# A change to a kernel

A Trainium2 kernel in raw Bass. Each change is traced through the code before it is run; then its result is given, and at the end why.

## The inputs

From the reference program:

~~~python
kernel_name = 'mk_flamingo_gated_d1_seqx_r8_4a287d'
~~~

The reference program's inputs, by name, type and shape:

~~~text
x: float32 [8, 128, 256]
ctx_2048: float32 [8, 128, 256]
g_xattn: float32 [1]
g_ffn: float32 [1]
L0_xattn_ssm_kernel: float32 [16, 256]
L0_xattn_D: float32 [16]
L0_ffn_gating_w: float32 [256, 8]
L0_ffn_w1: float32 [8, 256, 1024]
L0_ffn_b1: float32 [8, 1024]
L0_ffn_w2: float32 [8, 1024, 256]
L0_ffn_b2: float32 [8, 256]
~~~

## The kernel

This version passes the check below. Parts that the changes do not touch are left out, as marked.

~~~python
from contextlib import ExitStack
import concourse.bass as bass
from concourse import mybir
F32 = mybir.dt.float32
F32R = mybir.dt.float32r
F16 = mybir.dt.float16
BF16 = mybir.dt.bfloat16
I32 = mybir.dt.int32
U32 = mybir.dt.uint32
ALU = mybir.AluOpType
ACT = mybir.ActivationFunctionType
AX_X = mybir.AxisListType.X
P = 128
HEAD_DIM = 8
TOP_K = 2
LN_EPS = 1e-5
NORM_EPS = 1e-8
OUT_OF_BOUNDS = 8192.0
def wait_for(engine, semaphore, value):
    if not isinstance(value, int) or value > 0:
        engine.wait_ge(semaphore, value)
def build_gated_block(nc, x, ctx, g_xattn, g_ffn, ssm_kernel, D_skip, gating_w, w1, b1, w2, b2, out):
    B, S, DM = x.shape
    H, L = ssm_kernel.shape
    E, _, HID = w1.shape
    HALVES = DM // P
    T = B * S
    CAP = -(-T * TOP_K * 5 // (E * 4))
    SLOTS = E * CAP
    TILES = SLOTS // P
    PAIRS = E // 2
    TPP = TILES // PAIRS
    CH = HID // P
    KVW = B * HEAD_DIM * HEAD_DIM
    HEAD_RING = 4
    KV_RING = 2
    SKEW = 2
    PROD_RING = 4
    HEAD_LOOPS = H // HEAD_RING
    GB = B // 2
    ENDS = 4
    EB = B // ENDS
    assert S == P and H * HEAD_DIM == P and L == DM and HALVES == 2 and KVW == 512
    assert 2 * CAP == TPP * P and TPP == 5 and CH == 8
    ROW = P + L
    skewed = nc.dram_tensor("skewed_kernels", (H, P * (ROW + 1)), F32, kind="Internal").ap()
    tokens_dram = nc.dram_tensor("tokens_dram", (T, DM), F32, kind="Internal").ap()
    picks_dram = nc.dram_tensor("picks_dram", (TOP_K * T, DM), F32, kind="Internal").ap()
    with ExitStack() as stack:
        def sb(name, shape, dt=F32):
            return stack.enter_context(nc.sbuf_tensor(name, shape, dt))
        def ps(name, shape, dt=F32):
            return stack.enter_context(nc.psum_tensor(name, shape, dt))
        def sem(name):
            return stack.enter_context(nc.semaphore(name))
        x_sb = sb("x_sb", [P, B, DM])
        ctx_sb = sb("ctx_sb", [P, B, DM])
        xn_sb = sb("xn_sb", [P, B, DM])
        ctxT = sb("ctxT", [P, HALVES, B, P])
        qT = sb("qT", [P, HALVES, B, P])
        attnT = sb("attnT", [P, HALVES, B, P])
# ... lines 62 to 64 left out
        kv_space = sb("kv_space", [P, KV_RING * HALVES * KVW])
        kv = [kv_space[:, i * HALVES * KVW:(i + 1) * HALVES * KVW].rearrange("p (k c) -> p k c", k=HALVES)
              for i in range(KV_RING)]
        prod = [sb(f"prod{i}", [P, KVW]) for i in range(PROD_RING)]
        xnT = [kv_space[:, i * GB * S:(i + 1) * GB * S] for i in range(HALVES)]
        logitsT = sb("logitsT", [E, GB * S])
        ident = sb("ident", [P, P])
        gate_sb = sb("gate_sb", [P, HALVES, E])
        bias_rows = sb("bias_rows", [E * (CH + HALVES), P])
        biasT = sb("biasT", [P, E * (CH + HALVES)])
        gates2 = sb("gates2", [P, 2])
        tanh2 = sb("tanh2", [P, 2])
        stats = sb("stats", [P, B, 6])
        moments = sb("moments", [P, B, 2])
        rstd = sb("rstd", [P, B])
        minus_half = sb("minus_half", [P, B])
        neg_mean = sb("neg_mean", [P, B])
        shift = sb("shift", [P, GB])
        NR = TOP_K * B
        POOL_HOTS = 4
        expert_iota = sb("expert_iota", [P, E])
# ... lines 86 to 88 left out
        before = sb("before", [P, P], BF16)
        ones = sb("ones", [P, P], BF16)
        logits = sb("logits", [P, B, E])
        small = sb("small", [P, 4, B])
# ... lines 93 to 108 left out
        tile_ids = sb("tile_ids", [P, NR, TILES], F16)
        col_hot = sb("col_hot", [P, NR, P], F16)
# ... lines 111 to 119 left out
        in_hi = [sb(f"in_hi{a}", [P, HALVES, CAP], F32R) for a in range(2)]
        in_lo = [sb(f"in_lo{a}", [P, HALVES, CAP], F32R) for a in range(2)]
        hid = [sb(f"hid{i}", [P, CAP]) for i in range(2)]
        HR = 4
        hid_hi = [sb(f"hid_hi{i}", [P, CAP], F32R) for i in range(HR)]
        hid_lo = [sb(f"hid_lo{i}", [P, CAP], F32R) for i in range(HR)]
        outT = qT[:].rearrange("p k b c -> p (k b c)")[:, 0:HALVES * 2 * CAP].rearrange("p (k s) -> p k s", k=HALVES)
# ... lines 127 to 129 left out
        bank = [ps(f"bank{i}", [P, 512]) for i in range(8)]
        conv_bank = bank[0:4]
        turn_bank = bank[4:6]
        misc_bank = bank[6]
        pos_bank = bank[7]
        up_bank = bank[0:2]
        down_bank = [bank[2:4], bank[4:6]]
        back_bank = bank[6]
# ... lines 138 to 140 left out
        x_loaded = [sem(f"x_loaded{q}") for q in range(2)]
# ... lines 142 to 146 left out
        consts_made = sem("consts_made")
        dve_step = sem("dve_step")
        pool_step = sem("pool_step")
        act_step = sem("act_step")
        turned = sem("turned")
        turn_out = sem("turn_out")
        variance_ready = sem("variance_ready")
        rstd_ready = sem("rstd_ready")
        shift_ready = sem("shift_ready")
        q_ready = sem("q_ready")
        kv_ready = sem("kv_ready")
        kv_used = sem("kv_used")
        conv_ready = sem("conv_ready")
        conv_used = sem("conv_used")
        multiplied = sem("multiplied")
        summed = sem("summed")
        back_turned = sem("back_turned")
        x2_ready = sem("x2_ready")
        xn_ready = [sem(f"xn_ready{q}") for q in range(2)]
        xn_stored = sem("xn_stored")
        xn_turned = sem("xn_turned")
        xnT_ready = sem("xnT_ready")
        gated = sem("gated")
        logitsT_ready = sem("logitsT_ready")
        logits_turned = sem("logits_turned")
        tanh_ready = sem("tanh_ready")
        shifted = sem("shifted")
        exp_ready = sem("exp_ready")
# ... lines 175 to 206 left out
        def row_bank(t, alone):
            return turn_in if alone and t % 2 else back_bank
        INPUTS_AT = (2, 6)
        SPLITS_AT = 2
        PIECES = 4
        PW = HALVES * HID // PIECES
        def w1_block(t, k, c):
            return t[:, k * HID + c * P:k * HID + (c + 1) * P]
        def w2_block(t, c, m):
            return t[:, c * DM + m * P:c * DM + (m + 1) * P]
# ... lines 217 to 228 left out
            def skew(n):
                heads = slice(SKEW * n, SKEW * (n + 1))
                dst = bass.AP(skewed.tensor, SKEW * n * P * (ROW + 1),
                              [[P * (ROW + 1), SKEW], [ROW + 1, P], [1, ROW]])
                sp.dma_start(dst, kern_sb[heads, :].unsqueeze(1).broadcast_to([SKEW, P, ROW])
                             ).then_inc(kern_in_dram[n], 16)
            def load_toeplitz(j, ring):
                for i in range(HEAD_RING):
                    if not ring and i % SKEW == 0:
                        sp.wait_ge(kern_in_dram[i // SKEW], 16)
                    if ring:
                        sp.wait_ge(kv_used, HEAD_RING * (j - 1) + i + 1)
                    src = skewed[bass.ds(HEAD_RING * j + i, 1), 0:P * ROW].rearrange("a (m l) -> (a m) l", m=P)
                    sp.dma_start(toep[i][:], src[:, P:P + L]).then_inc(toep_loaded[i], 16)
# ... lines 243 to 254 left out
            def load_weights(g, a):
                n = 2 * g + a
                sp.dma_start(w_raw[a][0][:].rearrange("p (k h) -> p k h", k=HALVES),
                             w1[bass.ds(n, 1)].rearrange("e (k p) h -> p (e k) h", p=P)
                             ).then_inc(w_loaded[a][0], 16)
                sp.dma_start(w_raw[a][1][:].rearrange("p (c d) -> p c d", c=CH),
                             w2[bass.ds(n, 1)].rearrange("e (c p) d -> p (e c) d", p=P)
                             ).then_inc(w_loaded[a][1], 16)
# ... lines 263 to 295 left out
        def _(pool):
            nc.gpsimd.memset(ident[:], 0.0).then_inc(pool_step, 1)
            nc.gpsimd.memset(ones[:], 1.0).then_inc(pool_step, 1)
            pool.wait_ge(pool_step, 2)
            nc.gpsimd.affine_select(out=ident[:], in_=ident[:], pattern=[[-1, P]], compare_op=ALU.not_equal,
                                    fill=1.0, base=0, channel_multiplier=1).then_inc(consts_made, 1)
            nc.gpsimd.affine_select(out=before[:], in_=ones[:], pattern=[[1, P]], compare_op=ALU.is_gt,
                                    fill=0.0, base=0, channel_multiplier=-1).then_inc(consts_made, 1)
            nc.gpsimd.iota(expert_iota[:], [[1, E]], base=0, channel_multiplier=0,
                           allow_small_or_imprecise_dtypes=True).then_inc(consts_made, 1)
            nc.gpsimd.iota(tile_iota[:], [[1, TILES]], base=0, channel_multiplier=0,
                           allow_small_or_imprecise_dtypes=True).then_inc(consts_made, 1)
            nc.gpsimd.iota(col_iota[:], [[1, P]], base=0, channel_multiplier=0,
                           allow_small_or_imprecise_dtypes=True).then_inc(consts_made, 1)
            nc.gpsimd.iota(item_id[:], [[S, B], [T, TOP_K]], base=1, channel_multiplier=1,
                           allow_small_or_imprecise_dtypes=True).then_inc(consts_made, 1)
            nc.gpsimd.memset(minus_half[:], -0.5).then_inc(pool_step, 1)
            nc.gpsimd.memset(zeros[:], 0.0).then_inc(zeroed, 1)
            def make_kv(j, first):
                for i in range(HEAD_RING):
                    h = HEAD_RING * j + i
                    if not first or i >= KV_RING:
                        pool.wait_ge(kv_used, h - KV_RING + 1)
                    for half in range(HALVES):
                        c = ctxT[:, half, :, bass.ds(HEAD_DIM * h, HEAD_DIM)]
                        shape = [P, B, HEAD_DIM, HEAD_DIM]
                        nc.gpsimd.tensor_tensor(
                            kv[i % KV_RING][:, half, :].rearrange("p (b j i) -> p b j i", b=B, j=HEAD_DIM),
                            c.unsqueeze(3).broadcast_to(shape), c.unsqueeze(2).broadcast_to(shape),
                            ALU.mult).then_inc(kv_ready, 1)
            def inverse_deviation(count):
                pool.wait_ge(variance_ready, count)
                group = slice(GB * ((count - 1) % 2), GB * ((count - 1) % 2 + 1))
                nc.gpsimd.tensor_tensor(rstd[:, group], rstd[:, group], minus_half[:, group], ALU.pow
                                        ).then_inc(rstd_ready, 1)
# ... lines 331 to 337 left out
            def w2_piece(n, a, q):
                pool.wait_ge(w_hi_ready, 2 * PIECES * n + PIECES + q + 1)
                cols = slice(q * PW, (q + 1) * PW)
                nc.gpsimd.tensor_tensor(w_lo[a][1][:, cols], w_raw[a][1][:, cols],
                                        w_hi[a][1][:, cols].bitcast(F32), ALU.subtract).then_inc(w2_lo_ready, 1)
            last_token = nc.gpsimd.to_reg(T - 1)
            last_pick = nc.gpsimd.to_reg(TOP_K * T - 1)
            def gather(g, tiles):
                for t in tiles:
                    nc.gpsimd.indirect_dma_start(
                        gathered[:, t, :], None, tokens_dram,
                        bass.IndirectOffsetOnAxis(ap=source_row[:, TPP * g + t:TPP * g + t + 1], axis=0),
                        bounds_check=last_token, oob_is_err=False).then_inc(gather_a if t < 3 else gather_b, 16)
            def scatter(g, t):
                pool.wait_ge(row_ready, TPP * g + t + 1)
                nc.gpsimd.indirect_dma_start(
                    picks_dram, bass.IndirectOffsetOnAxis(ap=target_row[:, TPP * g + t:TPP * g + t + 1], axis=0),
                    rows[:, t, :], None,
                    bounds_check=last_pick, oob_is_err=False).then_inc(scattered, 16)
            for q in range(PIECES):
                w2_piece(0, 0, q)
            inverse_deviation(3)
            pool.wait_ge(rstd_ready, 3)
            nc.gpsimd.tensor_tensor(shift[:], neg_mean[:, 0:GB], rstd[:, 0:GB], ALU.mult).then_inc(shift_ready, 1)
            inverse_deviation(4)
            pool.wait_ge(slot_col_ready, 1)
            for r in range(NR - POOL_HOTS, NR):
                nc.gpsimd.tensor_scalar(col_hot[:, r, :], col_iota[:], slot_col[:, r // TOP_K, r % TOP_K:r % TOP_K + 1], None,
                                        ALU.is_equal).then_inc(pool_hots, 1)
            pool.wait_ge(xn_stored, 16 * 2)
            pool.wait_ge(rows_known, 2)
            gather(0, range(TPP))
            pool.wait_ge(picks_zeroed, 16 * TOP_K)
            for g in range(PAIRS):
                for q in range(PIECES):
# ... lines 373 to 375 left out
                if g < PAIRS - 1:
                    pool.wait_ge(in_turned, HALVES * (2 * g + 2))
                    gather(g + 1, range(TPP))
                for q in range(PIECES):
# ... lines 380 to 386 left out
        def _(pe):
            def turn(use, src, half, b0):
                wait_for(pe, turn_out, use - 1)
                for q in range(4):
                    b = b0 + q
                    last = pe.transpose(turn_bank[use % 2][:, q * P:(q + 1) * P],
                                        src[:, b, half * P:(half + 1) * P], ident[:])
                last.then_inc(turned, 1)
            pe.wait_ge(consts_made, 1)
            use = 0
            for b0 in (0, GB):
                pe.wait_ge(ctx_loaded[b0 // GB], 16)
                for half in range(HALVES):
                    turn(use, ctx_sb, half, b0)
                    use += 1
            for b0 in (0, GB):
                pe.wait_ge(q_ready, b0 + GB)
                for half in range(HALVES):
                    turn(use, xn_sb, half, b0)
                    use += 1
            pe.wait_ge(consts_loaded, 16 * 5)
            NB = E * (CH + HALVES)
            pe.transpose(misc_bank[:, 0:NB], bias_rows[:], ident[0:NB, 0:NB]).then_inc(turned, 1)
            def convolve(j, first):
                for i in range(HEAD_RING):
                    h = HEAD_RING * j + i
                    pe.wait_ge(toep_loaded[i], 16 * (j + 1))
                    pe.wait_ge(kv_ready, HALVES * (h + 1))
                    y0, y1 = conv_bank[2 * (i % 2)], conv_bank[2 * (i % 2) + 1]
                    k = kv[i % KV_RING]
                    if not first or i >= 2:
                        pe.wait_ge(conv_used, HALVES * (h - 1))
                    pe.matmul(y0[:], toep[i][:, 0:P], k[:, 0, :], start=True, stop=True).then_inc(conv_ready, 1)
                    pe.matmul(y1[:], toep[i][:, P:L], k[:, 0, :], start=True, stop=False)
                    pe.matmul(y1[:], toep[i][:, 0:P], k[:, 1, :], start=False, stop=True).then_inc(kv_used, 1)
            convolve(0, True)
            with pe.Fori(1, HEAD_LOOPS) as j:
                convolve(j, False)
            pe.wait_ge(summed, HALVES * H)
            for b in range(B):
                for half in range(HALVES):
                    last = pe.transpose(conv_bank[b // 2][:, (b % 2) * DM + half * P:(b % 2) * DM + (half + 1) * P],
                                        attnT[:, half, b, :], ident[:])
                last.then_inc(back_turned, 1)
            pe.wait_ge(turn_out, 8)
            for q in range(2):
                pe.wait_ge(xn_ready[q], GB)
                for half in range(HALVES):
                    if q == 1:
                        pe.wait_ge(xnT_ready, half + 1)
                    for b in range(GB):
                        last = pe.transpose(turn_bank[half][:, b * S:(b + 1) * S],
                                            xn_sb[:, q * GB + b, half * P:(half + 1) * P], ident[:])
                    last.then_inc(xn_turned, 1)
                for half in range(HALVES):
                    pe.wait_ge(xnT_ready, HALVES * q + half + 1)
                    last = pe.matmul(pos_bank[0:E, :], gate_sb[:, half, :], xnT[half],
                                     start=(half == 0), stop=(half == HALVES - 1))
                last.then_inc(gated, 1)
                pe.wait_ge(logitsT_ready, q + 1)
                for b in range(GB):
                    col = 256 + (q * GB + b) * E
                    last = pe.transpose(misc_bank[:, col:col + E], logitsT[:, b * S:(b + 1) * S], ident[0:E, 0:E])
            last.then_inc(logits_turned, 1)
            pe.wait_ge(taken_ready, 1)
            flat = taken[:].rearrange("p b e -> p (b e)")
            for b in range(B - 1):
# ... lines 454 to 459 left out
            for r in range(NR):
                if r < NR - POOL_HOTS:
                    pe.wait_ge(dve_hots, r + 1)
                else:
                    pe.wait_ge(pool_hots, r - (NR - POOL_HOTS) + 1)
                last = pe.matmul(misc_bank[:, 128:128 + TILES], col_hot[:, r, :], tile_ids[:, r, :],
                                 start=(r == 0), stop=(r == NR - 1))
            last.then_inc(table_ready, 1)
            def inputs(g, a, half):
                if half == 0:
                    pe.wait_ge(gather_a, 16 * 3 * (g + 1))
                    if a == 1:
                        pe.wait_ge(gather_b, 16 * 2 * (g + 1))
                wait_for(pe, in_lo_ready, HALVES * (2 * g + a))
                if half == 1:
                    wait_for(pe, row_ready, TPP * g - 3)
                if a == 0:
                    pieces = [(0, 0, P, 0), (1, 0, P, P), (2, 0, P // 2, 2 * P)]
                else:
                    pieces = [(3, 0, P, P // 2), (4, 0, P, P // 2 + P), (2, P // 2, P, 0)]
                for t, p0, p1, col in pieces:
                    last = pe.transpose(in_bank[half][:, col:col + p1 - p0],
                                        gathered[p0:p1, t, half * P:(half + 1) * P], ident[p0:p1, p0:p1])
                last.then_inc(in_turned, 1)
# ... lines 484 to 509 left out
            def back(g, t, alone=False):
                if t == 0:
                    pe.wait_ge(outT_ready, 2 * g + 1)
                if t == 2:
                    pe.wait_ge(outT_ready, 2 * g + 2)
                if t == 2 and not alone:
                    pe.wait_ge(in_lo_ready, HALVES * (2 * g + 4))
                wait_for(pe, row_ready, TPP * g + t - (1 if alone else 0))
                for half in range(HALVES):
                    last = pe.transpose(row_bank(t, alone)[:, half * P:(half + 1) * P],
                                        outT[:, half, t * P:(t + 1) * P], ident[:])
                last.then_inc(out_turned, 1)
            def pair(g, first, last):
                for a in range(2):
                    n = 2 * g + a
                    for c in range(CH):
                        up(n, a, c)
                        if c >= 2:
                            down(n, a, c - 2)
                        elif a == 1 or not first:
                            down(n - 1, 1 - a, c + CH - 2)
                        if a == 0 and not first and 3 <= c < 6:
                            back(g - 1, c - 1)
                        if a == 1 and 3 <= c < 5:
                            back(g, c - 3)
                        if c == INPUTS_AT[a] and not (last and a == 1):
                            for half in range(HALVES):
                                inputs(g + a, 1 - a, half)
            pe.wait_ge(rows_known, 2)
            inputs(0, 0, 0)
            inputs(0, 0, 1)
            pair(0, True, False)
            with pe.Fori(1, PAIRS - 1) as g:
# ... lines 543 to 549 left out
        def _(act):
            for use in range(8):
                dst, half, b0 = (ctxT if use < 4 else qT), use % 2, GB * (use // 2 % 2)
                act.wait_ge(turned, use + 1)
                nc.scalar.copy(dst[:, half, b0:b0 + GB, :].rearrange("p b c -> p (b c)"),
                               turn_bank[use % 2][:]).then_inc(turn_out, 1)
            act.wait_ge(consts_loaded, 16 * 5)
            nc.scalar.activation(tanh2[:], gates2[:], ACT.Tanh).then_inc(tanh_ready, 1)
            act.wait_ge(turned, 9)
            nc.scalar.copy(biasT[:], misc_bank[:, 0:E * (CH + HALVES)]).then_inc(act_step, 1)
            def split(g, a, piece):
                m, q = piece // PIECES, piece % PIECES
                n = 2 * g + a
                if q == 0:
                    act.wait_ge(w_loaded[a][m], 16 * (g + 1))
                    if m == 0:
                        wait_for(act, up_done, CH * (n - 1))
                    else:
                        wait_for(act, down_done, CH * (n - 1))
                cols = slice(q * PW, (q + 1) * PW)
                nc.scalar.copy(w_hi[a][m][:, cols], w_raw[a][m][:, cols]).then_inc(w_hi_ready, 1)
            def input_high(g, a, half):
                n2 = 2 * (2 * g + a) + half
                act.wait_ge(in_turned, n2 + 1)
                if half == 0:
                    wait_for(act, up_done, CH * (2 * g + a - 1))
                nc.scalar.copy(in_hi[a][:, half, :], in_bank[half][:, 0:CAP]).then_inc(in_hi_ready, 1)
            def hidden(n, c):
                act.wait_ge(up_done, CH * n + c + 1)
                wait_for(act, hid_lo_ready, CH * n + c - 1)
                nc.scalar.activation(hid[c % 2][:], up_bank[c % 2][:, 0:CAP], ACT.Relu,
                                     bias=biasT[:, bass.ds(CH * n + c, 1)]).then_inc(hid_ready, 1)
            def output(n, a, g):
                act.wait_ge(down_done, CH * (n + 1))
                wait_for(act, out_turned, TPP * g)
                for m in range(HALVES):
                    last = nc.scalar.activation(outT[:, m, a * CAP:(a + 1) * CAP], down_bank[a][m][:, 0:CAP],
                                                ACT.Identity, bias=biasT[:, bass.ds(E * CH + HALVES * n + m, 1)])
                last.then_inc(outT_ready, 1)
            for piece in range(2 * PIECES):
                split(0, 0, piece)
            act.wait_ge(shift_ready, 1)
            for b in range(GB):
                nc.scalar.activation(xn_sb[:, b, :], x_sb[:, b, :], ACT.Identity, bias=shift[:, b:b + 1],
                                     scale=rstd[:, b:b + 1]).then_inc(xn_ready[0], 1)
            for q in range(2):
                for half in range(HALVES):
                    act.wait_ge(xn_turned, HALVES * q + half + 1)
                    if q == 1:
                        act.wait_ge(gated, 1)
                    nc.scalar.copy(xnT[half], turn_bank[half][:]).then_inc(xnT_ready, 1)
                act.wait_ge(gated, q + 1)
                nc.scalar.copy(logitsT[:], pos_bank[0:E, :]).then_inc(logitsT_ready, 1)
            act.wait_ge(shifted, 1)
            nc.scalar.activation(probs[:], logits[:], ACT.Exp).then_inc(exp_ready, 1)
            act.wait_ge(act_step, 1)
            input_high(0, 0, 0)
            input_high(0, 0, 1)
            def pair(g, first, last):
                for a in range(2):
                    n = 2 * g + a
                    for c in range(CH):
                        hidden(n, c)
                        if c == 1 and (a == 1 or not first):
                            output(n - 1, 1 - a, g if a == 1 else g - 1)
                        if c >= 1 and not (last and a == 1):
                            g2, a2 = (g, 1) if a == 0 else (g + 1, 0)
                            if c == INPUTS_AT[a]:
                                for half in range(HALVES):
                                    input_high(g2, a2, half)
                            if 0 <= c - SPLITS_AT < PIECES:
                                split(g2, a2, 2 * (c - SPLITS_AT))
                                split(g2, a2, 2 * (c - SPLITS_AT) + 1)
# ... lines 623 to 628 left out
        def _(dve):
            steps = [0]
            def step(ins):
                steps[0] += 1
                ins.then_inc(dve_step, 1)
                dve.wait_ge(dve_step, steps[0])
            step(nc.vector.memset(kern_sb[:, 0:P], 0.0))
            dve.wait_ge(kern_loaded, 32)
            nc.vector.tensor_tensor(kern_sb[:, P:P + 1], kern_sb[:, P:P + 1], D_sb[:], ALU.add
                                    ).then_inc(kern_padded, 1)
            def statistics(group):
                for b in group:
                    last = nc.vector.bn_stats(stats[:, b, :], x_sb[:, b, :])
                step(last)
                for b in group:
                    last = nc.vector.bn_aggr(moments[:, b, :], stats[:, b, :])
                step(last)
                cols = slice(group[0], group[-1] + 1)
                nc.vector.tensor_scalar(neg_mean[:, cols], moments[:, cols, 0], -1.0, None, ALU.mult)
                nc.vector.tensor_scalar(rstd[:, cols], moments[:, cols, 1], LN_EPS, None, ALU.add
                                        ).then_inc(variance_ready, 1)
            def normalize(group, count, ready):
                dve.wait_ge(rstd_ready, count)
                for b in group:
                    nc.vector.tensor_scalar(xn_sb[:, b, :], x_sb[:, b, :], moments[:, b, 0:1], rstd[:, b:b + 1],
                                            ALU.subtract, ALU.mult).then_inc(ready, 1)
            groups = [range(q * GB, (q + 1) * GB) for q in range(2)]
            for q in range(2):
                dve.wait_ge(x_loaded[q], 16)
                statistics(groups[q])
            for q in range(2):
                normalize(groups[q], q + 1, q_ready)
            ITEMS = HALVES * HEAD_RING
            product = [t[:].rearrange("p (b j i) -> p b j i", b=B, j=HEAD_DIM) for t in prod]
            def multiply(j, k, first):
                h, half = HEAD_RING * j + k // HALVES, k % HALVES
                dve.wait_ge(kv_used if half else conv_ready, h + 1)
                if not first or k >= PROD_RING:
                    dve.wait_ge(summed, ITEMS * j + k - PROD_RING + 1)
                q = qT[:, half, :, bass.ds(HEAD_DIM * h, HEAD_DIM)]
                nc.vector.tensor_tensor(
                    product[k % PROD_RING], conv_bank[k % 4][:].rearrange("p (b j i) -> p b j i", b=B, j=HEAD_DIM),
                    q.unsqueeze(2).broadcast_to([P, B, HEAD_DIM, HEAD_DIM]), ALU.mult).then_inc(conv_used, 1)
            def add_up(j, k):
                h, half = HEAD_RING * j + k // HALVES, k % HALVES
                dve.wait_ge(conv_used, ITEMS * j + k + 1)
                nc.vector.tensor_reduce(attnT[:, half, :, bass.ds(HEAD_DIM * h, HEAD_DIM)],
                                        product[k % PROD_RING],
                                        AX_X, ALU.add).then_inc(summed, 1)
            def attend(j, first):
                for k in range(ITEMS):
                    multiply(j, k, first)
                    if k > 0:
                        add_up(j, k - 1)
                    elif not first:
                        add_up(j - 1, ITEMS - 1)
            dve.wait_ge(turn_out, 8)
            attend(0, True)
            with dve.Fori(1, HEAD_LOOPS) as j:
                attend(j, False)
            add_up(HEAD_LOOPS - 1, ITEMS - 1)
            dve.wait_ge(tanh_ready, 1)
            for q in range(2):
                for b in groups[q]:
                    dve.wait_ge(back_turned, 2 * (b // 2) + 2)
                    last = nc.vector.scalar_tensor_tensor(
                        out=x_sb[:, b, :], in0=conv_bank[b // 2][:, (b % 2) * DM:(b % 2 + 1) * DM],
                        scalar=tanh2[:, 0:1], in1=x_sb[:, b, :], op0=ALU.mult, op1=ALU.add)
                step(last)
                statistics(groups[q])
            normalize(groups[1], 4, xn_ready[1])
            def w1_split(g, a, q):
                n = 2 * g + a
                dve.wait_ge(w_hi_ready, 2 * PIECES * n + q + 1)
                cols = slice(q * PW, (q + 1) * PW)
                nc.vector.tensor_tensor(w_lo[a][0][:, cols], w_raw[a][0][:, cols],
                                        w_hi[a][0][:, cols].bitcast(F32), ALU.subtract).then_inc(w1_lo_ready, 1)
            for q in range(PIECES):
                w1_split(0, 0, q)
            dve.wait_ge(logits_turned, 1)
            lg = misc_bank[:, 256:256 + B * E].rearrange("p (b e) -> p b e", b=B)
            bc = [P, B, E]
            step(nc.vector.tensor_reduce(small[:, 0, :], lg, AX_X, ALU.max))
            nc.vector.tensor_tensor(logits[:], lg, small[:, 0, :].unsqueeze(2).broadcast_to(bc), ALU.subtract
                                    ).then_inc(shifted, 1)
            dve.wait_ge(exp_ready, 1)
            step(nc.vector.tensor_reduce(small[:, 1, :], probs[:], AX_X, ALU.add))
            step(nc.vector.reciprocal(small[:, 2, :], small[:, 1, :]))
# ... lines 717 to 723 left out
            nc.vector.tensor_copy(chosen[:], top8_at[:, :, 0:TOP_K])
            dve.wait_ge(consts_made, 6)
            bke = [P, B, TOP_K, E]
            step(nc.vector.tensor_tensor(onehot[:], top8_at[:, :, 0:TOP_K].unsqueeze(3).broadcast_to(bke),
# ... lines 728 to 743 left out
            nc.vector.tensor_tensor(tile_ids[:], tile_hot[:],
                                    item_id[:].rearrange("p b k -> p (b k)").unsqueeze(2).broadcast_to(bt),
                                    ALU.mult).then_inc(tiles_marked, 1)
            dve.wait_ge(slot_col_ready, 1)
            for r in range(NR - POOL_HOTS):
                nc.vector.tensor_scalar(col_hot[:, r, :], col_iota[:], slot_col[:, r // TOP_K, r % TOP_K:r % TOP_K + 1], None,
                                        ALU.is_equal).then_inc(dve_hots, 1)
            dve.wait_ge(table_ready, 1)
            table = misc_bank[:, 128:128 + TILES]
            nc.vector.tensor_scalar(table_a[:], table, float(T), -float(T), ALU.is_gt, ALU.mult)
            nc.vector.tensor_scalar(table_b[:], table, 1.0, -1.0, ALU.max, ALU.add)
            step(nc.vector.tensor_scalar(table_c[:], table, 0.0, OUT_OF_BOUNDS, ALU.is_equal, ALU.mult))
            nc.vector.tensor_tensor(source_row[:], table_b[:], table_a[:], ALU.add).then_inc(rows_known, 1)
            nc.vector.tensor_tensor(target_row[:], table_c[:], table_b[:], ALU.add).then_inc(rows_known, 1)
            both = top8[:, :, 0:TOP_K]
            step(nc.vector.tensor_reduce(small[:, 3, :], both, AX_X, ALU.add))
# ... lines 760 to 762 left out
            step(nc.vector.tensor_tensor(weight[:], both, small[:, 3, :].unsqueeze(2).broadcast_to([P, B, TOP_K]),
                                         ALU.mult))
            step(nc.vector.tensor_tensor(weight[:], weight[:], dropped[:], ALU.mult))
            def input_low(g, a, half):
                n2 = 2 * (2 * g + a) + half
                dve.wait_ge(in_hi_ready, n2 + 1)
                nc.vector.tensor_tensor(in_lo[a][:, half, :], in_bank[half][:, 0:CAP],
                                        in_hi[a][:, half, :].bitcast(F32), ALU.subtract).then_inc(in_lo_ready, 1)
            def hidden_split(n, c):
                dve.wait_ge(hid_ready, CH * n + c + 1)
                wait_for(dve, down_done, CH * n + c - HR + 1)
                nc.vector.tensor_copy(hid_hi[c % HR][:], hid[c % 2][:]).then_inc(hid_hi_ready, 1)
                dve.wait_ge(hid_hi_ready, CH * n + c + 1)
                nc.vector.tensor_tensor(hid_lo[c % HR][:], hid[c % 2][:], hid_hi[c % HR][:].bitcast(F32),
                                        ALU.subtract).then_inc(hid_lo_ready, 1)
            def row_tile(g, t, alone=False):
                dve.wait_ge(out_turned, TPP * g + t + 1)
                if t == 0:
                    wait_for(dve, scattered, 16 * TPP * g)
                nc.vector.tensor_copy(rows[:, t, :], row_bank(t, alone)[:, 0:DM]).then_inc(row_ready, 1)
            input_low(0, 0, 0)
            input_low(0, 0, 1)
            def pair(g, first, last):
                for a in range(2):
                    n = 2 * g + a
                    for c in range(CH):
                        hidden_split(n, c)
                        if a == 0 and not first and 3 <= c < 6:
                            row_tile(g - 1, c - 1)
                        if a == 1 and 3 <= c < 5:
                            row_tile(g, c - 3)
                        if c >= 1 and not (last and a == 1):
                            g2, a2 = (g, 1) if a == 0 else (g + 1, 0)
                            if c == INPUTS_AT[a]:
                                for half in range(HALVES):
                                    input_low(g2, a2, half)
                            if 0 <= c - SPLITS_AT < PIECES:
                                w1_split(g2, a2, c - SPLITS_AT)
# ... lines 801 to 806 left out
            def first_pick(b):
                nc.vector.scalar_tensor_tensor(out=x_sb[:, b, :], in0=picks[0][:, b, :],
                                               scalar=weight[:, b, 0:1], in1=x_sb[:, b, :],
                                               op0=ALU.mult, op1=ALU.add).then_inc(first_added, 1)
            def second_pick(b):
                dve.wait_ge(first_added, b + 1)
                nc.vector.scalar_tensor_tensor(out=xn_sb[:, b, :], in0=picks[1][:, b, :],
                                               scalar=weight[:, b, 1:2], in1=x_sb[:, b, :],
                                               op0=ALU.mult, op1=ALU.add).then_inc(result_ready, 1)
            for q in range(ENDS):
                dve.wait_ge(picks_loaded[q], 16 * TOP_K)
                for b in range(q * EB, (q + 1) * EB):
                    first_pick(b)
                for b in range(q * EB, (q + 1) * EB):
                    second_pick(b)
_INS = ['x', 'ctx_2048', 'g_xattn', 'g_ffn', 'L0_xattn_ssm_kernel', 'L0_xattn_D', 'L0_ffn_gating_w',
        'L0_ffn_w1', 'L0_ffn_b1', 'L0_ffn_w2', 'L0_ffn_b2']
def kernel(**inputs):
# ... lines 825 to 829 left out
    for name in _INS:
        a = np.ascontiguousarray(inputs[name])
        arrays[f"in_{name}"] = a
        args.append(nc.dram_tensor(f"in_{name}", a.shape, mybir.dt.from_np(a.dtype), kind="ExternalInput").ap())
    out = nc.dram_tensor("out", arrays["in_x"].shape, F32, kind="ExternalOutput").ap()
# ... lines 835 to 838 left out
~~~

## The check

Each version is built for the chip and then run in the instruction-level simulator with its race detector on. The run must end, and the outputs must be finite and agree with the reference within bounds. A version can fail by a data race, a semaphore race, a deadlock, NaN or inf, wrong values, a read of memory that it has not written, or a refusal by the build. The simulator fills memory that was never written with NaN and refuses most reads of bytes that still belong to an earlier tile. The race detector takes semaphore waits and drains, with what follows from them, as order. Queue order serves between TensorE's matmuls and transposes, except in the row-tile case below; on another engine it does not order a compute instruction's write after an earlier compute instruction's read, whatever the distance. It also counts as data races, when nothing orders them, two engines on one PSUM bank and 32-partition quadrant, reads included; two matmuls from different row tiles of one tiling mode into one bank and quadrant; and two Pool instructions in which different Q7 cores both read or both write the same 16 partitions, the cores being counted from each operand's start partition. A wait on an engine's compute instruction covers its earlier compute instructions. Most reads of SBUF or PSUM bytes last written under another tensor's name are refused, padding included.

## Change 1, to the kernel above

~~~diff
--- before.py
+++ after.py
@@ -66,8 +66,6 @@
         kv = [kv_space[:, i * HALVES * KVW:(i + 1) * HALVES * KVW].rearrange("p (k c) -> p k c", k=HALVES)
               for i in range(KV_RING)]
         prod = [sb(f"prod{i}", [P, KVW]) for i in range(PROD_RING)]
-        xnT = [kv_space[:, i * GB * S:(i + 1) * GB * S] for i in range(HALVES)]
-        logitsT = sb("logitsT", [E, GB * S])
         ident = sb("ident", [P, P])
         gate_sb = sb("gate_sb", [P, HALVES, E])
         bias_rows = sb("bias_rows", [E * (CH + HALVES), P])
@@ -79,7 +77,10 @@
         rstd = sb("rstd", [P, B])
         minus_half = sb("minus_half", [P, B])
         neg_mean = sb("neg_mean", [P, B])
-        shift = sb("shift", [P, GB])
+        shift = sb("shift", [P, B])
+        deviation = sb("deviation", [P, B])
+        gate_c = sb("gate_c", [P, HALVES, E])
+        scaled_gate = sb("scaled_gate", [P, HALVES, E])
         NR = TOP_K * B
         POOL_HOTS = 4
         expert_iota = sb("expert_iota", [P, E])
@@ -120,6 +121,8 @@
         in_hi = [sb(f"in_hi{a}", [P, HALVES, CAP], F32R) for a in range(2)]
         in_lo = [sb(f"in_lo{a}", [P, HALVES, CAP], F32R) for a in range(2)]
         hid = [sb(f"hid{i}", [P, CAP]) for i in range(2)]
+        ones_f = hid[0][:, 0:P]
+        scaled_ident = hid[1][:, 0:P]
         HR = 4
         hid_hi = [sb(f"hid_hi{i}", [P, CAP], F32R) for i in range(HR)]
         hid_lo = [sb(f"hid_lo{i}", [P, CAP], F32R) for i in range(HR)]
@@ -130,8 +133,9 @@
         bank = [ps(f"bank{i}", [P, 512]) for i in range(8)]
         conv_bank = bank[0:4]
         turn_bank = bank[4:6]
-        misc_bank = bank[6]
-        pos_bank = bank[7]
+        x2_bank = [bank[6], bank[7], bank[4], bank[5]]
+        gate_bank = bank[0]
+        pos_bank = bank[1]
         up_bank = bank[0:2]
         down_bank = [bank[2:4], bank[4:6]]
         back_bank = bank[6]
@@ -153,22 +157,20 @@
         variance_ready = sem("variance_ready")
         rstd_ready = sem("rstd_ready")
         shift_ready = sem("shift_ready")
+        gate_summed = sem("gate_summed")
+        gate_centered = sem("gate_centered")
+        gate_scaled = sem("gate_scaled")
         q_ready = sem("q_ready")
         kv_ready = sem("kv_ready")
         kv_used = sem("kv_used")
         conv_ready = sem("conv_ready")
         conv_used = sem("conv_used")
-        multiplied = sem("multiplied")
         summed = sem("summed")
-        back_turned = sem("back_turned")
         x2_ready = sem("x2_ready")
+        x2_kept = sem("x2_kept")
         xn_ready = [sem(f"xn_ready{q}") for q in range(2)]
         xn_stored = sem("xn_stored")
-        xn_turned = sem("xn_turned")
-        xnT_ready = sem("xnT_ready")
         gated = sem("gated")
-        logitsT_ready = sem("logitsT_ready")
-        logits_turned = sem("logits_turned")
         tanh_ready = sem("tanh_ready")
         shifted = sem("shifted")
         exp_ready = sem("exp_ready")
@@ -310,6 +312,7 @@
             nc.gpsimd.iota(item_id[:], [[S, B], [T, TOP_K]], base=1, channel_multiplier=1,
                            allow_small_or_imprecise_dtypes=True).then_inc(consts_made, 1)
             nc.gpsimd.memset(minus_half[:], -0.5).then_inc(pool_step, 1)
+            nc.gpsimd.memset(ones_f, 1.0).then_inc(consts_made, 1)
             nc.gpsimd.memset(zeros[:], 0.0).then_inc(zeroed, 1)
             def make_kv(j, first):
                 for i in range(HEAD_RING):
@@ -356,10 +359,12 @@
                     bounds_check=last_pick, oob_is_err=False).then_inc(scattered, 16)
             for q in range(PIECES):
                 w2_piece(0, 0, q)
-            inverse_deviation(3)
-            pool.wait_ge(rstd_ready, 3)
-            nc.gpsimd.tensor_tensor(shift[:], neg_mean[:, 0:GB], rstd[:, 0:GB], ALU.mult).then_inc(shift_ready, 1)
-            inverse_deviation(4)
+            for q in range(2):
+                inverse_deviation(3 + q)
+                pool.wait_ge(rstd_ready, 3 + q)
+                part = slice(q * GB, (q + 1) * GB)
+                nc.gpsimd.tensor_tensor(shift[:, part], neg_mean[:, part], rstd[:, part], ALU.mult
+                                        ).then_inc(shift_ready, 1)
             pool.wait_ge(slot_col_ready, 1)
             for r in range(NR - POOL_HOTS, NR):
                 nc.gpsimd.tensor_scalar(col_hot[:, r, :], col_iota[:], slot_col[:, r // TOP_K, r % TOP_K:r % TOP_K + 1], None,
@@ -392,7 +397,13 @@
                     last = pe.transpose(turn_bank[use % 2][:, q * P:(q + 1) * P],
                                         src[:, b, half * P:(half + 1) * P], ident[:])
                 last.then_inc(turned, 1)
+            def place_x(q):
+                pe.wait_ge(x_loaded[q], 16)
+                for b in range(q * GB, (q + 1) * GB):
+                    pe.matmul(x2_bank[b // 2][:, (b % 2) * DM:(b % 2 + 1) * DM], ident[:], x_sb[:, b, :],
+                              start=(b % 2 == 0), stop=False, skip_group_check=True)
             pe.wait_ge(consts_made, 1)
+            place_x(0)
             use = 0
             for b0 in (0, GB):
                 pe.wait_ge(ctx_loaded[b0 // GB], 16)
@@ -406,7 +417,14 @@
                     use += 1
             pe.wait_ge(consts_loaded, 16 * 5)
             NB = E * (CH + HALVES)
-            pe.transpose(misc_bank[:, 0:NB], bias_rows[:], ident[0:NB, 0:NB]).then_inc(turned, 1)
+            pe.wait_ge(turn_out, 7)
+            pe.transpose(turn_bank[0][:, 0:NB], bias_rows[:], ident[0:NB, 0:NB]).then_inc(turned, 1)
+            pe.wait_ge(consts_made, 7)
+            pe.wait_ge(turn_out, 8)
+            for half in range(HALVES):
+                last = pe.matmul(turn_bank[1][:, 0:E], ones_f, gate_sb[:, half, :],
+                                 start=(half == 0), stop=(half == HALVES - 1))
+            last.then_inc(gate_summed, 1)
             def convolve(j, first):
                 for i in range(HEAD_RING):
                     h = HEAD_RING * j + i
@@ -422,32 +440,25 @@
             convolve(0, True)
             with pe.Fori(1, HEAD_LOOPS) as j:
                 convolve(j, False)
-            pe.wait_ge(summed, HALVES * H)
-            for b in range(B):
+            pe.wait_ge(act_step, 1)
+            pe.wait_ge(gate_centered, 1)
+            place_x(1)
+            pe.wait_ge(gate_scaled, 2)
+            for i in range(B // 2):
                 for half in range(HALVES):
-                    last = pe.transpose(conv_bank[b // 2][:, (b % 2) * DM + half * P:(b % 2) * DM + (half + 1) * P],
-                                        attnT[:, half, b, :], ident[:])
-                last.then_inc(back_turned, 1)
-            pe.wait_ge(turn_out, 8)
-            for q in range(2):
-                pe.wait_ge(xn_ready[q], GB)
-                for half in range(HALVES):
-                    if q == 1:
-                        pe.wait_ge(xnT_ready, half + 1)
-                    for b in range(GB):
-                        last = pe.transpose(turn_bank[half][:, b * S:(b + 1) * S],
-                                            xn_sb[:, q * GB + b, half * P:(half + 1) * P], ident[:])
-                    last.then_inc(xn_turned, 1)
-                for half in range(HALVES):
-                    pe.wait_ge(xnT_ready, HALVES * q + half + 1)
-                    last = pe.matmul(pos_bank[0:E, :], gate_sb[:, half, :], xnT[half],
-                                     start=(half == 0), stop=(half == HALVES - 1))
-                last.then_inc(gated, 1)
-                pe.wait_ge(logitsT_ready, q + 1)
-                for b in range(GB):
-                    col = 256 + (q * GB + b) * E
-                    last = pe.transpose(misc_bank[:, col:col + E], logitsT[:, b * S:(b + 1) * S], ident[0:E, 0:E])
-            last.then_inc(logits_turned, 1)
+                    pe.wait_ge(summed, HALVES * (H - 1) + half + 1)
+                    for b in (2 * i, 2 * i + 1):
+                        col = (b % 2) * DM + half * P
+                        last = pe.matmul(x2_bank[i][:, col:col + P], attnT[:, half, b, :], scaled_ident,
+                                         start=False, stop=(b % 2 == 1 and half == 1), skip_group_check=True)
+                last.then_inc(x2_ready, 1)
+            for part, (rows_on, gate) in enumerate(((attnT, scaled_gate), (qT, gate_c))):
+                for b in range(B):
+                    for half in range(HALVES):
+                        col = (part * B + b) * E
+                        last = pe.matmul(gate_bank[:, col:col + E], rows_on[:, half, b, :], gate[:, half, :],
+                                         start=(part == b == half == 0), stop=(half == 1), skip_group_check=True)
+            last.then_inc(gated, 1)
             pe.wait_ge(taken_ready, 1)
             flat = taken[:].rearrange("p b e -> p (b e)")
             for b in range(B - 1):
@@ -462,7 +473,7 @@
                     pe.wait_ge(dve_hots, r + 1)
                 else:
                     pe.wait_ge(pool_hots, r - (NR - POOL_HOTS) + 1)
-                last = pe.matmul(misc_bank[:, 128:128 + TILES], col_hot[:, r, :], tile_ids[:, r, :],
+                last = pe.matmul(gate_bank[:, 128:128 + TILES], col_hot[:, r, :], tile_ids[:, r, :],
                                  start=(r == 0), stop=(r == NR - 1))
             last.then_inc(table_ready, 1)
             def inputs(g, a, half):
@@ -536,6 +547,7 @@
                             for half in range(HALVES):
                                 inputs(g + a, 1 - a, half)
             pe.wait_ge(rows_known, 2)
+            pe.wait_ge(x2_kept, B // 2)
             inputs(0, 0, 0)
             inputs(0, 0, 1)
             pair(0, True, False)
@@ -556,7 +568,12 @@
             act.wait_ge(consts_loaded, 16 * 5)
             nc.scalar.activation(tanh2[:], gates2[:], ACT.Tanh).then_inc(tanh_ready, 1)
             act.wait_ge(turned, 9)
-            nc.scalar.copy(biasT[:], misc_bank[:, 0:E * (CH + HALVES)]).then_inc(act_step, 1)
+            nc.scalar.copy(biasT[:], turn_bank[0][:, 0:E * (CH + HALVES)]).then_inc(act_step, 1)
+            act.wait_ge(tanh_ready, 1)
+            nc.scalar.activation(scaled_ident, ident[:], ACT.Identity, scale=tanh2[:, 0:1]).then_inc(gate_scaled, 1)
+            act.wait_ge(gate_centered, 1)
+            nc.scalar.activation(scaled_gate[:], gate_c[:], ACT.Identity, scale=tanh2[:, 0:1]
+                                 ).then_inc(gate_scaled, 1)
             def split(g, a, piece):
                 m, q = piece // PIECES, piece % PIECES
                 n = 2 * g + a
@@ -588,20 +605,19 @@
                 last.then_inc(outT_ready, 1)
             for piece in range(2 * PIECES):
                 split(0, 0, piece)
-            act.wait_ge(shift_ready, 1)
-            for b in range(GB):
-                nc.scalar.activation(xn_sb[:, b, :], x_sb[:, b, :], ACT.Identity, bias=shift[:, b:b + 1],
-                                     scale=rstd[:, b:b + 1]).then_inc(xn_ready[0], 1)
-            for q in range(2):
-                for half in range(HALVES):
-                    act.wait_ge(xn_turned, HALVES * q + half + 1)
-                    if q == 1:
-                        act.wait_ge(gated, 1)
-                    nc.scalar.copy(xnT[half], turn_bank[half][:]).then_inc(xnT_ready, 1)
-                act.wait_ge(gated, q + 1)
-                nc.scalar.copy(logitsT[:], pos_bank[0:E, :]).then_inc(logitsT_ready, 1)
+            def normalize(q):
+                act.wait_ge(shift_ready, q + 1)
+                for b in range(q * GB, (q + 1) * GB):
+                    nc.scalar.activation(xn_sb[:, b, :], x2_bank[b // 2][:, (b % 2) * DM:(b % 2 + 1) * DM],
+                                         ACT.Identity, bias=shift[:, b:b + 1], scale=rstd[:, b:b + 1]
+                                         ).then_inc(xn_ready[q], 1)
+            normalize(0)
             act.wait_ge(shifted, 1)
             nc.scalar.activation(probs[:], logits[:], ACT.Exp).then_inc(exp_ready, 1)
+            normalize(1)
+            for i in range(B // 2):
+                nc.scalar.copy(x_sb[:, 2 * i:2 * i + 2, :].rearrange("p b d -> p (b d)"), x2_bank[i][:]
+                               ).then_inc(x2_kept, 1)
             act.wait_ge(act_step, 1)
             input_high(0, 0, 0)
             input_high(0, 0, 1)
@@ -636,9 +652,15 @@
             dve.wait_ge(kern_loaded, 32)
             nc.vector.tensor_tensor(kern_sb[:, P:P + 1], kern_sb[:, P:P + 1], D_sb[:], ALU.add
                                     ).then_inc(kern_padded, 1)
-            def statistics(group):
+            def of_batch(source, b):
+                if source is x_sb:
+                    return x_sb[:, b, :]
+                return source[b // 2][:, (b % 2) * DM:(b % 2 + 1) * DM]
+            def statistics(group, source):
                 for b in group:
-                    last = nc.vector.bn_stats(stats[:, b, :], x_sb[:, b, :])
+                    if source is not x_sb:
+                        dve.wait_ge(x2_ready, b // 2 + 1)
+                    last = nc.vector.bn_stats(stats[:, b, :], of_batch(source, b))
                 step(last)
                 for b in group:
                     last = nc.vector.bn_aggr(moments[:, b, :], stats[:, b, :])
@@ -655,9 +677,14 @@
             groups = [range(q * GB, (q + 1) * GB) for q in range(2)]
             for q in range(2):
                 dve.wait_ge(x_loaded[q], 16)
-                statistics(groups[q])
+                statistics(groups[q], x_sb)
             for q in range(2):
                 normalize(groups[q], q + 1, q_ready)
+            nc.vector.reciprocal(deviation[:], rstd[:])
+            dve.wait_ge(gate_summed, 1)
+            nc.vector.scalar_tensor_tensor(
+                out=gate_c[:], in0=turn_bank[1][:, 0:E].unsqueeze(1).broadcast_to([P, HALVES, E]),
+                scalar=-1.0 / DM, in1=gate_sb[:], op0=ALU.mult, op1=ALU.add).then_inc(gate_centered, 1)
             ITEMS = HALVES * HEAD_RING
             product = [t[:].rearrange("p (b j i) -> p b j i", b=B, j=HEAD_DIM) for t in prod]
             def multiply(j, k, first):
@@ -687,29 +714,24 @@
             with dve.Fori(1, HEAD_LOOPS) as j:
                 attend(j, False)
             add_up(HEAD_LOOPS - 1, ITEMS - 1)
-            dve.wait_ge(tanh_ready, 1)
             for q in range(2):
-                for b in groups[q]:
-                    dve.wait_ge(back_turned, 2 * (b // 2) + 2)
-                    last = nc.vector.scalar_tensor_tensor(
-                        out=x_sb[:, b, :], in0=conv_bank[b // 2][:, (b % 2) * DM:(b % 2 + 1) * DM],
-                        scalar=tanh2[:, 0:1], in1=x_sb[:, b, :], op0=ALU.mult, op1=ALU.add)
-                step(last)
-                statistics(groups[q])
-            normalize(groups[1], 4, xn_ready[1])
+                statistics(groups[q], x2_bank)
             def w1_split(g, a, q):
                 n = 2 * g + a
                 dve.wait_ge(w_hi_ready, 2 * PIECES * n + q + 1)
                 cols = slice(q * PW, (q + 1) * PW)
                 nc.vector.tensor_tensor(w_lo[a][0][:, cols], w_raw[a][0][:, cols],
                                         w_hi[a][0][:, cols].bitcast(F32), ALU.subtract).then_inc(w1_lo_ready, 1)
-            for q in range(PIECES):
-                w1_split(0, 0, q)
-            dve.wait_ge(logits_turned, 1)
-            lg = misc_bank[:, 256:256 + B * E].rearrange("p (b e) -> p b e", b=B)
+            dve.wait_ge(gated, 1)
             bc = [P, B, E]
-            step(nc.vector.tensor_reduce(small[:, 0, :], lg, AX_X, ALU.max))
-            nc.vector.tensor_tensor(logits[:], lg, small[:, 0, :].unsqueeze(2).broadcast_to(bc), ALU.subtract
+            of_attn, of_queries = (gate_bank[:, part * B * E:(part + 1) * B * E].rearrange("p (b e) -> p b e", b=B)
+                                   for part in range(2))
+            step(nc.vector.tensor_tensor(logits[:], of_queries, deviation[:].unsqueeze(2).broadcast_to(bc), ALU.mult))
+            step(nc.vector.tensor_tensor(logits[:], of_attn, logits[:], ALU.add))
+            dve.wait_ge(rstd_ready, 4)
+            step(nc.vector.tensor_tensor(logits[:], logits[:], rstd[:].unsqueeze(2).broadcast_to(bc), ALU.mult))
+            step(nc.vector.tensor_reduce(small[:, 0, :], logits[:], AX_X, ALU.max))
+            nc.vector.tensor_tensor(logits[:], logits[:], small[:, 0, :].unsqueeze(2).broadcast_to(bc), ALU.subtract
                                     ).then_inc(shifted, 1)
             dve.wait_ge(exp_ready, 1)
             step(nc.vector.tensor_reduce(small[:, 1, :], probs[:], AX_X, ALU.add))
@@ -749,7 +771,7 @@
                 nc.vector.tensor_scalar(col_hot[:, r, :], col_iota[:], slot_col[:, r // TOP_K, r % TOP_K:r % TOP_K + 1], None,
                                         ALU.is_equal).then_inc(dve_hots, 1)
             dve.wait_ge(table_ready, 1)
-            table = misc_bank[:, 128:128 + TILES]
+            table = gate_bank[:, 128:128 + TILES]
             nc.vector.tensor_scalar(table_a[:], table, float(T), -float(T), ALU.is_gt, ALU.mult)
             nc.vector.tensor_scalar(table_b[:], table, 1.0, -1.0, ALU.max, ALU.add)
             step(nc.vector.tensor_scalar(table_c[:], table, 0.0, OUT_OF_BOUNDS, ALU.is_equal, ALU.mult))
@@ -763,6 +785,8 @@
             step(nc.vector.tensor_tensor(weight[:], both, small[:, 3, :].unsqueeze(2).broadcast_to([P, B, TOP_K]),
                                          ALU.mult))
             step(nc.vector.tensor_tensor(weight[:], weight[:], dropped[:], ALU.mult))
+            for q in range(PIECES):
+                w1_split(0, 0, q)
             def input_low(g, a, half):
                 n2 = 2 * (2 * g + a) + half
                 dve.wait_ge(in_hi_ready, n2 + 1)
@@ -813,6 +837,7 @@
                 nc.vector.scalar_tensor_tensor(out=xn_sb[:, b, :], in0=picks[1][:, b, :],
                                                scalar=weight[:, b, 1:2], in1=x_sb[:, b, :],
                                                op0=ALU.mult, op1=ALU.add).then_inc(result_ready, 1)
+            dve.wait_ge(x2_kept, B // 2)
             for q in range(ENDS):
                 dve.wait_ge(picks_loaded[q], 16 * TOP_K)
                 for b in range(q * EB, (q + 1) * EB):
~~~

### Trace

**Step 1. Hunks in order.**
- Buffers: `xnT` and `logitsT` go. `shift` widens to B. `deviation`, `gate_c` and `scaled_gate` are new. `ones_f` and `scaled_ident` are views of `hid[0]` and `hid[1]`.
- Banks: `x2_bank` = banks 6, 7, 4, 5; `gate_bank` = 0; `pos_bank` = 1 (was 7); `misc_bank` goes.
- Semaphores: `gate_summed`, `gate_centered`, `gate_scaled` and `x2_kept` are new. Six old ones go.
- Pool: one memset added (`consts_made` reaches 7); `shift` is computed for both halves.
- PE: `place_x`; bias transpose into bank 4; column sums into bank 5; x2 accumulated in PSUM; gate products in bank 0; table in bank 0; a wait on `x2_kept`.
- ACT: scaled identity and gate, `normalize(0)` and `normalize(1)` out of PSUM, four copies into `x_sb`.
- DVE: `deviation`, `gate_c`, statistics from PSUM, logits formula, `w1_split` moved later, an `x2_kept` wait.

**Step 2. Sizes.** KVW = 512 gives B = 8 and GB = 4. 2·CAP = 640 gives CAP = 320 and E = 8. TILES is 20, NB is 80 and H is 16. Each `hid` has 320 columns, so a 128-column view fits. SBUF shrinks: `logitsT` took 2048 bytes per partition and the additions take under 200.

**Step 3. Is the algebra right?** `ones_f` against both halves of `gate_sb` gives each gate column's sum on every partition. With scalar -1/256, `gate_c` is the gate minus its column mean, so each column sums to zero. Then (x2 − mean)·gate = x2·gate_c. `qT` holds (x − mean)·rstd1, so `qT`·gate_c times 1/rstd1 is x·gate_c. `attnT` times `scaled_gate` adds tanh·attn·gate_c. A multiply by the second `rstd` finishes the logits. For x2, attnT.T @ (tanh·I) is tanh times the transposed attention, added to ident.T @ x. The values match up to fp32 rounding.

**Step 4. Accumulation bits.** `place_x(0)`: b=0 starts bank 6, and b=1 with start=False finds clear bits at columns 256-511 and overwrites. b=2 and b=3 do the same in bank 7. The Trainium skill's PSUM page says `first_mm` clears the bits of the whole bank in the written quadrants and a later matmul without it overwrites where they are clear. Does anything start a group in bank 6 or 7 before the `attnT` matmuls? The bias transpose now goes to bank 4, the sums to bank 5, the convolution to 0-3. Nothing printed does, so the x bits survive. `place_x(1)` does likewise in banks 4 and 5. The gate products have `start=(part == b == half == 0)`, true once; the remaining columns of 0-127 overwrite at half 0 and add at half 1. The table's start at column 128 comes after DVE has read those logits.

**Step 5. Banks 4 and 5 before `place_x(1)`.** The bias transpose waits `turn_out` 7, the copy of use 6, which used bank 4. The sums wait `turn_out` 8, the copy of use 7 from bank 5. ACT's read of bank 4 is closed by `pe.wait_ge(act_step, 1)`, and DVE's read of bank 5 by `pe.wait_ge(gate_centered, 1)`. In between, ACT reads bank 4 while PE and DVE use bank 5: distinct banks.

**Step 6. `ones_f`, `scaled_ident`.** Pool's memset is the seventh `consts_made` increment and PE waits for 7. `tanh2` is waited for through `tanh_ready`. ACT has `ident` through `turned`, since PE had waited for `consts_made`. PE waits `gate_scaled` 2, covering both ACT writes. `hidden` rewrites `hid` only after `up_done`, later on PE than the reads. DVE reads `gate_sb` after `gate_summed`, behind PE's `consts_loaded` wait.

**Step 7. `summed` waits.** Half 0 waits 2·15+1 = 31, which is head 15 half 0; half 1 waits 32. Items finish in head-then-half order, so half 0 of every head is present at 31. At 32 each convolution bank has also been read, since `add_up` follows `conv_used`; this protects bank 0 from the gate matmuls and bank 1 from `pos_bank` use.

**Step 8. Does DVE meet PE or ACT in an x2 bank?** Batches 0-1 wait `x2_ready` 1 (bank 6) while PE goes on in 7; batches 6-7 wait 4 (bank 5). ACT `normalize(0)` waits `shift_ready` 1, behind Pool's `variance_ready` 3, hence after DVE's reads of 6 and 7; DVE is then in 4 and 5. `normalize(1)` waits `shift_ready` 2, after those too. The copies follow on ACT. PE's next use of 4-7 is behind `pe.wait_ge(x2_kept, B // 2)`. DVE meanwhile reads banks 0 and 1.

**Step 9. Write after read on DVE.** `reciprocal(deviation, rstd)` reads what the second `statistics` rewrites. Queue order does not serve, but `step(last)` on bn_stats waits on a later DVE instruction, which covers it. `rstd_ready` 2 precedes the reciprocal and 4 precedes the multiply. Each logits instruction is stepped; the last subtraction follows the stepped max.

**Step 10. `x_sb` and `xn_sb`.** ACT's copies into `x_sb` come behind `shift_ready` 2, hence behind all `x2_ready` increments and both `place_x` calls. `first_pick` waits `x2_kept` 4. ACT's writes into `xn_sb` stand behind PE's q transposes by the same chain. `xn_ready[1]` still gets four increments. Outputs in `qT` begin after `down_done`, so the gate matmuls have read it.

**Step 11. Bank 0 table against `up`.** `up_bank[0]` is now the table's bank. DVE reads it three times; the third is stepped and `rows_known` comes later, so PE's `rows_known` 2 protects it. The omitted DVE lines may read `pos_bank`; those before `rows_known` are covered alike.

**Step 12. Cycles?** DVE waits `gate_summed`, needing `q_ready` 8 and `turn_out` 8, both issued earlier. ACT waits `gate_centered` before its splits; Pool's `w2_piece` needs only those splits. ACT waits `shifted` before `normalize(1)`; DVE needs for it `gated` and `rstd_ready` 4, neither of which needs ACT there. The moved `w1_split` precedes DVE's first input work and `up` consumes it. No loop closes.

**Step 13. Operands.** Every new DVE instruction has one PSUM input, and Pool touches only SBUF. Matmul widths are 256, 128 and 8 in single banks, all fp32.

**Step 14. Forecast.** The omitted lines (definitions, store waits, position matmuls) might name something removed; nothing printed shows it. The riskiest new access is ACT and DVE reading x2 banks that PE later reuses, closed by `pe.wait_ge(x2_kept, B // 2)` and the `shift_ready` chain. Near-tied expert choices carry a small rounding risk. A pass is expected.

Verdict before the run: it passes the check (chance of passing: 85 in 100).

### Result

The version passed the check.

## Why change 1 passed

A near version failed with a data race:

~~~text
PsumBankConflict: PSUM bank conflict (core 0): DVE READ(bank6) and the earlier PE WRITE(bank6) both use PSUM bank 6, partitions 0-31, and nothing orders them: the earlier instruction is PE instruction #97 and engine DVE is only synchronized with PE instructions through #96.
Prior Instruction I-614 :  PE Matmult out=[dt.float32@bank6_set+384:[[512, 128], [1, 128]]] in=[dt.float32@hid1_set:[[320, 128], [1, 128]], dt.float32@attnT_set+1152:[[2048, 128], [1, 128]]] start_tensor_calc=False stop_tensor_calc=True tile_size=(128, 128) tile_position=(0, 0)  update:S[x2_ready]++1
[cut]
~~~

From that version to this one:

~~~diff
--- before.py
+++ after.py
@@ -445,13 +445,12 @@
             place_x(1)
             pe.wait_ge(gate_scaled, 2)
-            for q in range(2):
+            for i in range(B // 2):
                 for half in range(HALVES):
                     pe.wait_ge(summed, HALVES * (H - 1) + half + 1)
-                    for b in range(q * GB, (q + 1) * GB):
+                    for b in (2 * i, 2 * i + 1):
                         col = (b % 2) * DM + half * P
-                        last = pe.matmul(x2_bank[b // 2][:, col:col + P], attnT[:, half, b, :], scaled_ident,
+                        last = pe.matmul(x2_bank[i][:, col:col + P], attnT[:, half, b, :], scaled_ident,
                                          start=False, stop=(b % 2 == 1 and half == 1), skip_group_check=True)
-                        if half == 1:
-                            last.then_inc(x2_ready, 1)
+                last.then_inc(x2_ready, 1)
             for part, (rows_on, gate) in enumerate(((attnT, scaled_gate), (qT, gate_c))):
                 for b in range(B):
@@ -661,5 +660,5 @@
                 for b in group:
                     if source is not x_sb:
-                        dve.wait_ge(x2_ready, b + 1)
+                        dve.wait_ge(x2_ready, b // 2 + 1)
                     last = nc.vector.bn_stats(stats[:, b, :], of_batch(source, b))
                 step(last)
~~~

The easiest place to break is the handover of the `x2_bank` banks from PE to the `bn_stats` reads on DVE. One bank holds two batches, so a batch may be read only when all four `attnT` matmuls into its bank are done. Here `for b in (2 * i, 2 * i + 1)` finishes both batches, and a single `last.then_inc(x2_ready, 1)` follows per bank. DVE's `dve.wait_ge(x2_ready, b // 2 + 1)` therefore covers every PE write into that bank, while PE goes on in another one.

The near version incremented once per batch at `half == 1` and waited `x2_ready, b + 1`. After batch 0's increment DVE could read bank 6 while PE still had batch 1's matmul to finish there. The message names that write: `bank6_set+384`, which is batch 1, half 1 (256 + 128), with `attnT_set+1152` = 1024 + 128. DVE was synchronized only through PE #96, and the write is #97. The columns are disjoint, but the PSUM page makes the unit of collision the bank and 32-partition quadrant, not the address, and the message applies the same rule. The page reports such overlaps on trn2 as `PSUM_COLLISION` with wrong reads.

The trace in hindsight. The forecast was right. Step 8 decided it: "Batches 0-1 wait `x2_ready` 1 (bank 6) while PE goes on in 7". One sentence of step 13 is false: "Every new DVE instruction has one PSUM input". The `reciprocal` into `deviation`, the multiply of `logits` by `rstd`, and the max and the subtraction on `logits` read only SBUF. What holds, and what the PSUM page asks, is at most one tensor input from PSUM, so the conclusion stands. The sizes in step 2 hold on recount: `shift` grows by 16 bytes, `deviation` takes 32, `gate_c` and `scaled_gate` 64 each, 176 in all, against 2048 for `logitsT` (512 fp32). Step 14 left open the omitted lines, such as the position matmuls; the pass settles that they break nothing in the simulator.

When a PE result is read by another engine straight from PSUM, check that the semaphore counts whole banks: the wait must cover every matmul into that bank and quadrant that PE does not hold back until the read is done, not just the columns read.
